# A change to a kernel

A Trainium2 kernel in raw Bass. Each change is traced through the code before it is run; then its result is given, and at the end why.

## The inputs

From the reference program:

~~~python
kernel_name = 'mk_xattn_ffn_d1_seqx_r8_f9c058'
~~~

The reference program's inputs, by name, type and shape:

~~~text
x: float32 [16, 56, 128]
ctx_1024: float32 [16, 1500, 128]
mask_BxSxS2_bf1: bool [16, 56, 1500]
L0_xattn_Wq: float32 [16, 128, 64]
L0_xattn_Wk: float32 [16, 128, 64]
L0_xattn_Wv: float32 [16, 128, 64]
L0_xattn_Wo: float32 [1024, 128]
L0_ffn_ln1_w: float32 [128]
L0_ffn_ln2_w: float32 [128]
L0_ffn_wq: float32 [128, 128]
L0_ffn_wk: float32 [128, 64]
L0_ffn_wv: float32 [128, 64]
L0_ffn_wo: float32 [128, 128]
L0_ffn_router_w: float32 [128, 8]
L0_ffn_w_gate: float32 [8, 128, 448]
L0_ffn_w_up: float32 [8, 128, 448]
L0_ffn_w_down: float32 [8, 448, 128]
~~~

## The kernel

This version passes the check below. Parts that the changes do not touch are left out, as marked.

~~~python
from contextlib import ExitStack
import concourse.bass as bass
from concourse import mybir
ALU = mybir.AluOpType
ACT = mybir.ActivationFunctionType
AX_X = mybir.AxisListType.X
F32 = mybir.dt.float32
F32R = mybir.dt.float32r
BF16 = mybir.dt.bfloat16
I32 = mybir.dt.int32
U8 = mybir.dt.uint8
B, SQ, D = 16, 56, 128
SK = 1500
H, DH = 16, 64
KT = 125
NT = SK // KT
HALF = H // 2 * SQ
COLS = H * SQ
UNITS = 2 * NT
KV = 8
SMALL = 12
HA, DA, E, M = 16, 8, 8, 448
MT = 112
NM = M // MT
RMS_EPS = 1e-6
SCALE_A = float(1.0 / DA ** 0.5)
NP = 6
LAG = 3
PAIRS = B // 2
ROW2 = 64
ROWS = ROW2 + SQ
CH = 500
NCH = SK // CH
HP = H // 2
MAXES = HP * NCH
BIG = 2.0 ** 100
SCALE = float(1.0 / SQ ** 0.5)
LN_EPS = 1e-5
SPLIT_V = 512
MAX_COUNT = (0, 0, 0, 0, 1, 2, 2, 2, 2, 1, 2, 1, 1, 2, 1, 2, 1, 1, 2, 1, 0, 0, 0, 0)
MAX_AT = [range(sum(MAX_COUNT[:u]), sum(MAX_COUNT[:u + 1])) for u in range(UNITS)]
RSQRT_SEED, NEWTON_STEPS = 0x5F3759DF, 3
GSETS = 6
FOLD_AT, DEN_AT, PROJECT_AT, TURN_AT = (1, 2), 8, (9, 11, 12, 14, 16, 17, 19, 21), 21
HEADS_FOLD = 4
HEADS_OUT = 2
def xattn_ffn_kernel(nc: bass.Bass, t, out):
    ctx, cross = ExitStack(), ExitStack()
    with ctx:
        def kept(name, shape, dtype=F32):
            return ctx.enter_context(nc.sbuf_tensor(name, shape, dtype))
        def sb(name, shape, dtype=F32):
            return cross.enter_context(nc.sbuf_tensor(name, shape, dtype))
        def sem(name):
            return ctx.enter_context(nc.semaphore(name))
        x_rows = kept("x_rows", [128, PAIRS, D])
        ident = kept("ident", [128, 128])
        stats = kept("stats", [128, PAIRS, 6])
        moments = kept("moments", [128, PAIRS, 2])
        nrm = kept("nrm", [128, 4, PAIRS])
        attn_w = {n: kept(f"attn_{n}", [D, D]) for n in ("q", "q_turned", "k", "k_turned", "v", "o")}
        router = kept("router", [D, E])
        ln_w = kept("ln_w", [D, 2])
        cos_t, sin_t = kept("cos_t", [D, ROW2]), kept("sin_t", [D, ROW2])
        head_sel = kept("head_sel", [D, HA])
        v_sel = kept("v_sel", [2 * SQ, D])
        ones = sb("ones", [128, 128])
        row_sel = sb("row_sel", [ROW2, COLS])
        pair_sel = sb("pair_sel", [ROW2 + HP, HP, 2 * SQ])
        w_left = sb("w_left", [2 * DH, H, D])
        w_right = sb("w_right", [2 * DH, H, D])
        wq, wv, wk, wo = w_left[0:DH], w_left[DH:2 * DH], w_right[0:DH], w_right[DH:2 * DH]
        a_w = sb("a_w", [D, H, D])
        b_w = sb("b_w", [D, H, D])
        xn = sb("xn", [128, PAIRS, D])
        xnT = sb("xnT", [128, PAIRS, D])
        xq = sb("xq", [D, SQ])
        raw_kT = sb("raw_kT", [D, SK])
        raw_v = sb("raw_v", [KT, NT * D])
        raw_mask = sb("raw_mask", [2 * SQ, SK], U8)
        kT_hi = [sb(f"kT_hi{i}", [D, SK], F32R) for i in range(2)]
# ... lines 82 to 84 left out
        bias_rows = sb("bias_rows", [2 * SQ, SK], BF16)
        bias_k = [sb(f"bias_k{i}", [ROW2 + HP, SK], F32R) for i in range(2)]
        shift = [sb(f"shift{i}", [ROW2 + HP, COLS], F32R) for i in range(2)]
        q_hi = [sb(f"q_hi{i}", [D, COLS], F32R) for i in range(2)]
        q_lo = [sb(f"q_lo{i}", [D, COLS], F32R) for i in range(2)]
        masked = [sb(f"masked{i}", [2 * SQ, CH], BF16) for i in range(2)]
        max_part = sb("max_part", [2 * SQ, HP, NCH])
        max_all = sb("max_all", [2 * SQ, HP])
        p = [sb(f"p{i}", [KT, HALF]) for i in range(NP)]
        p_hi = [sb(f"p_hi{i}", [KT, HALF], F32R) for i in range(NP)]
# ... lines 95 to 142 left out
        def bank(name):
            return ctx.enter_context(nc.psum_tensor(name, [128, 512], F32))
        scores = [bank(f"scores{i}") for i in range(2)]
        outT = [bank(f"outT{i}") for i in range(2)]
        maxs = [bank(f"maxs{i}") for i in range(2)]
        misc = [bank(f"misc{i}") for i in range(2)]
        s_x = sem("s_x")
        s_wqk, s_wvo, s_const = sem("s_wqk"), sem("s_wvo"), sem("s_const")
# ... lines 151 to 161 left out
        s_xq, s_q, s_q_hi, s_q_lo = sem("s_xq"), sem("s_q"), sem("s_q_hi"), sem("s_q_lo")
        s_max, s_max_used, s_max_all = sem("s_max"), sem("s_max_used"), sem("s_max_all")
        s_max_seen = sem("s_max_seen")
        s_maxT, s_shift = sem("s_maxT"), sem("s_shift")
        s_scores, s_p, s_p_lo = sem("s_scores"), sem("s_p"), sem("s_p_lo")
        s_pv = sem("s_pv")
# ... lines 168 to 192 left out
        def _(sp):
# ... lines 194 to 199 left out
            for c, name in ((ident, "ident"), (row_sel, "row_sel")):
                sp.dma_start(c[:], t[name]).then_inc(s_const, 16)
            sp.dma_start(pair_sel[ROW2:ROW2 + HP], t["pair_sel"]).then_inc(s_const, 16)
            def load(b):
                sp.dma_start(raw_kT[:], t["ctxT"][b]).then_inc(s_raw_kT, 16)
                for half in range(2):
                    sp.dma_start(raw_mask[SQ * half:SQ * half + SQ], t["mask"][b]).then_inc(s_raw_mask, 16)
                sp.dma_start(raw_v[:], t["ctx"][b]).then_inc(s_raw_v, 16)
# ... lines 208 to 238 left out
        def _(pe):
            banks = scores + outT
            for which, (w1, w2, loaded) in enumerate(((wq, wk, s_wqk), (wv, wo, s_wvo))):
                pe.wait_ge(loaded, 32)
                for g, bank_ in enumerate(banks):
# ... lines 244 to 247 left out
                                              w2[:, HEADS_FOLD * g + k, :], start=True, stop=True)
                    mm.then_inc(s_fold, 1)
                if not which:
                    pe.wait_ge(s_const, 48)
                    for i in range(PAIRS):
                        pe.wait_ge(s_xn, i + 1)
                        mm = nc.tensor.transpose(maxs[i // 4][:, (i % 4) * D:(i % 4) * D + D], xn[:, i, :], ident[:])
                        if i % 4 == 3:
                            mm.then_inc(s_xT, 1)
            def fold_queries(b, half):
                pe.wait_ge(s_xq, b + 1)
                for k in range(HP):
                    mm = nc.tensor.matmul(misc[half][:, k * SQ:(k + 1) * SQ], a_w[:, HP * half + k, :], xq[:],
                                          start=True, stop=True)
                mm.then_inc(s_q, 1)
            def max_scores(b, q, d, first=False):
                c, r = d // HP, d % HP
                if first and r == 0:
                    pe.wait_ge(s_kT_hi, c + 1)
                if d in (0, HP // 2):
                    pe.wait_ge(s_q_hi, 2 * b + 1 + d // (HP // 2))
                if not (first and d < 2):
                    pe.wait_ge(s_max_used, MAXES * b + d - 1)
                nc.tensor.matmul(maxs[d % 2][0:2 * SQ, 0:CH], q_hi[q][:, r * 2 * SQ:(r + 1) * 2 * SQ],
                                 kT_hi[q][:, c * CH:(c + 1) * CH], start=True, stop=True).then_inc(s_max, 1)
            def turn_maxima(b):
                pe.wait_ge(s_max_all, b + 1)
                nc.tensor.matmul(misc[0][ROW2:ROW2 + HP, 0:2 * SQ], max_all[:], ident[0:2 * SQ, 0:2 * SQ],
                                 start=True, stop=True).then_inc(s_maxT, 1)
            def score(b, q, u, first):
                ks, cs, out_ = slice(u // 2 * KT, u // 2 * KT + KT), slice(u % 2 * HALF, u % 2 * HALF + HALF), \
                    scores[u % 2][0:KT, 0:HALF]
                if first and u == 0:
                    pe.wait_ge(s_kT_lo, NCH)
                    pe.wait_ge(s_q_lo, 2)
                    pe.wait_ge(s_bias_k, NCH)
                if not (first and u < 2):
                    pe.wait_ge(s_p, UNITS * b + u - 1)
                nc.tensor.matmul(out_, kT_hi[q][:, ks], q_hi[q][:, cs], start=True, stop=False)
                nc.tensor.matmul(out_, kT_hi[q][:, ks], q_lo[q][:, cs], start=False, stop=False)
                nc.tensor.matmul(out_, kT_lo[q][:, ks], q_hi[q][:, cs], start=False, stop=False)
                if u == 0:
                    pe.wait_ge(s_shift, b + 1)
                nc.tensor.matmul(out_, bias_k[q][:, ks], shift[q][:, cs], start=False, stop=True).then_inc(s_scores, 1)
            def weigh(b, q, u, first):
                j, half = u // 2, u % 2
                vs, out_ = slice(j * D, (j + 1) * D), outT[half][:, 0:HALF]
                if first and u == 0:
                    pe.wait_ge(s_v_lo, NCH)
                if j == 0 and not first:
                    pe.wait_ge(s_o, 2 * b - 1 + half)
                pe.wait_ge(s_p_lo, UNITS * b + u + 1)
                nc.tensor.matmul(out_, v_hi[q][:, vs], p_hi[u % NP][:], start=(j == 0), stop=False)
                nc.tensor.matmul(out_, v_hi[q][:, vs], p_lo[u % NP][:], start=False, stop=False)
                nc.tensor.matmul(out_, v_lo[q][:, vs], p_hi[u % NP][:], start=False, stop=(j == NT - 1)) \
                    .then_inc(s_pv, 1)
            def denominators(b, q):
                pe.wait_ge(s_sum, UNITS * (b + 1))
                for h in range(H):
                    mm = nc.tensor.matmul(misc[1][ROW2 * q:ROW2 * q + SQ, h:h + 1], sums[q][:, h * SQ:(h + 1) * SQ],
                                          ones[0:KT, 0:1], start=True, stop=True)
                mm.then_inc(s_den, 1)
            def project(pair, g):
                if g == 1:
                    pe.wait_ge(s_inv, 2 * pair + 2)
                elif g > 1:
                    pe.wait_ge(s_y_add, H * pair + HEADS_OUT * (g - 1))
                for k in range(HEADS_OUT):
                    h = HEADS_OUT * g + k
                    mm = nc.tensor.matmul(misc[g % 2][0:ROWS, k * D:(k + 1) * D], o_pair[:, h, 0:ROWS], b_w[:, h, :],
                                          start=True, stop=True)
                mm.then_inc(s_y, 1)
            def step(b, q, pair=0, first=False, last=False):
                for u in range(UNITS):
                    score(b, q, u, first)
                    if u >= LAG:
                        weigh(b, q, u - LAG, first)
                    elif not first:
                        weigh(b - 1, 1 - q, UNITS - LAG + u, False)
                    if not last:
                        if u in FOLD_AT:
                            fold_queries(b + 1, FOLD_AT.index(u))
                        for d in MAX_AT[u]:
                            max_scores(b + 1, 1 - q, d)
                    if u == DEN_AT and not first:
                        denominators(b - 1, 1 - q)
                    if u in PROJECT_AT and q == 0 and not first:
                        project(pair, PROJECT_AT.index(u))
                    if u == TURN_AT and not last:
                        turn_maxima(b + 1)
            pe.wait_ge(s_folded, 2 * len(banks))
            pe.wait_ge(s_xT_used, 2)
            fold_queries(0, 0)
            fold_queries(0, 1)
            for d in range(MAXES):
                max_scores(0, 0, d, first=True)
            pe.wait_ge(s_q_lo, 2)
            turn_maxima(0)
            step(0, 0, first=True)
            with pe.Fori(0, PAIRS - 1) as i:
                step(2 * i + 1, 1)
                step(2 * i + 2, 0, pair=i)
            step(B - 1, 1, last=True)
            for u in range(UNITS - LAG, UNITS):
                weigh(B - 1, 1, u, False)
            denominators(B - 1, 1)
            pe.wait_ge(s_o, 2 * B)
            for g in range(H // HEADS_OUT):
                project(PAIRS - 1, g)
            bank = scores + outT + maxs + misc
            def batch(tile, b):
                return tile[:, ROW2 * b:ROW2 * b + SQ]
            def turn_rows(rows, done, sem_, free=None):
                for i in range(PAIRS):
                    pe.wait_ge(done, i + 1)
                    mm = nc.tensor.transpose(bank[4 + i // 4][:, i % 4 * 128:i % 4 * 128 + 128], rows[:, i, :], ident[:])
                    if i % 4 == 3:
                        mm.then_inc(sem_, 1)
# ... lines 366 to 375 left out
            for b in range(B):
                if b % 4 == 0 and b >= 8:
                    pe.wait_ge(s_v_sb, b // 4 - 1)
                mm = nc.tensor.matmul(bank[6 + b // 4 % 2][0:2 * SQ, b % 4 * D:b % 4 * D + D],
# ... lines 380 to 383 left out
            def attend(i):
                if i < 2:
                    pe.wait_ge(s_rope, 12)
                    pe.wait_ge(s_cast, 2)
                else:
                    pe.wait_ge(s_att_sub, i - 1)
                for h in range(2):
                    b = 2 * i + h
                    pe.wait_ge(s_kh, b + 1)
                    for c in range(2):
                        o = bank[2 * (i % 2) + c][ROW2 * h:ROW2 * h + SQ, 0:HALF]
                        nc.tensor.matmul(o, batch(qT, b), k_heads[b % 4][:, HP * c:HP * (c + 1), :],
                                         start=True, stop=False)
                        mm = nc.tensor.matmul(o, ident_b[:], causal[:, c * HALF:(c + 1) * HALF], start=False, stop=True)
                mm.then_inc(s_att, 1)
            def turn_attention(i):
                pe.wait_ge(s_att_exp, i + 1)
                if i:
                    pe.wait_ge(s_attT_sb, 2 * i)
                for hp in range(HA // 2):
                    mm = nc.tensor.transpose(bank[4 + hp // 4][0:2 * SQ, hp % 4 * ROWS:hp % 4 * ROWS + ROWS],
                                             att[i % 3][0:ROWS, 2 * hp:2 * hp + 2, :], ident[0:ROWS, 0:ROWS])
                mm.then_inc(s_attT, 1)
            def weigh_values(i):
                pe.wait_ge(s_attT_sb, 2 * (i + 1))
                pe.wait_ge(s_v_sb, 4)
                if i:
                    pe.wait_ge(s_ao_sb, i)
                for hp in range(HA // 2):
                    for h in range(2):
                        mm = nc.tensor.matmul(bank[6][ROW2 * h:ROW2 * h + SQ, 16 * hp:16 * hp + 16],
                                              attT[i % 2][:, hp, ROW2 * h:ROW2 * h + SQ],
                                              v_heads[:, 2 * i + h, 16 * hp:16 * hp + 16], start=True, stop=True)
                mm.then_inc(s_ao, 1)
            def turn_output(i):
                pe.wait_ge(s_ao_sb, i + 1)
                if i:
                    pe.wait_ge(s_z, i)
                nc.tensor.transpose(bank[7][:, 0:ROWS], ao[i % 2][0:ROWS, :], ident[0:ROWS, 0:ROWS]).then_inc(s_aoT, 1)
            def project_output(i):
                pe.wait_ge(s_aoT_sb, i + 1)
                nc.tensor.matmul(bank[7][0:ROWS, 128:256], aoT[i % 2][:], attn_w["o"][:], start=True, stop=True) \
                    .then_inc(s_wo, 1)
# ... lines 427 to 448 left out
            def columns(tile, half):
                return tile[:, half * 512:half * 512 + 512].rearrange("p (b n) -> p b n", n=ROW2)[:, :, 0:SQ]
            def spread_gates(e, half):
                pe.wait_ge(s_gT_lo, 2)
                if 2 * e + half >= 1:
                    pe.wait_ge(s_gc_sb, 2 * e + half)
                nc.tensor.matmul(bank[6][0:MT, 0:HALF], expert_sel[:, e, 0:MT], columns(gateT_hi, half),
                                 start=True, stop=False)
                nc.tensor.matmul(bank[6][0:MT, 0:HALF], expert_sel[:, e, 0:MT], columns(gateT_lo, half),
                                 start=False, stop=True).then_inc(s_gc, 1)
# ... lines 459 to 476 left out
            def down(n):
                e, half, m = n // (2 * NM), n // NM % 2, n % NM
                pe.wait_ge(s_act_lo, n + 1)
                o = bank[4 + half][:, 0:HALF]
                first, last = e == 0 and m == 0, e == E - 1 and m == NM - 1
                nc.tensor.matmul(o, down_hi[e % 2][:, m, :], act_hi[n % 3][:], start=first, stop=False)
                nc.tensor.matmul(o, down_hi[e % 2][:, m, :], act_lo[n % 3][:], start=False, stop=False)
                nc.tensor.matmul(o, down_lo[e % 2][:, m, :], act_hi[n % 3][:], start=False, stop=last) \
                    .then_inc(s_down, 1)
            steps = E * 2 * NM
# ... lines 487 to 498 left out
        def _(act):
            banks = scores + outT
            for which, w in enumerate((a_w, b_w)):
                for g, bank_ in enumerate(banks):
                    act.wait_ge(s_fold, len(banks) * which + g + 1)
                    nc.scalar.copy(w[:, HEADS_FOLD * g:HEADS_FOLD * (g + 1), :], bank_[:]).then_inc(s_folded, 1)
            def split_keys(b, q, c):
                if c == 0:
                    act.wait_ge(s_raw_kT, 16 * (b + 1))
                nc.scalar.copy(kT_hi[q][:, c * CH:(c + 1) * CH], raw_kT[:, c * CH:(c + 1) * CH]).then_inc(s_kT_hi, 1)
            def split_values(b, q, c):
                if c == 0:
                    act.wait_ge(s_raw_v, 16 * (b + 1))
                nc.scalar.copy(v_hi[q][:, c * SPLIT_V:(c + 1) * SPLIT_V], raw_v[:, c * SPLIT_V:(c + 1) * SPLIT_V]) \
                    .then_inc(s_v_hi, 1)
            def mask_rows(b, c):
                if c == 0:
                    act.wait_ge(s_raw_mask, 32 * (b + 1))
                nc.scalar.activation(bias_rows[:, c * CH:(c + 1) * CH], raw_mask[:, c * CH:(c + 1) * CH], ACT.Copy,
                                     bias=-BIG, scale=BIG).then_inc(s_bias_rows, 1)
            def mask_keys(b, q, c, first=False):
                if first and c == 0:
                    act.wait_ge(s_gset, GSETS)
                nc.scalar.activation(bias_k[q][0:SQ, c * CH:(c + 1) * CH], raw_mask[0:SQ, c * CH:(c + 1) * CH],
                                     ACT.Copy, bias=-BIG, scale=BIG).then_inc(s_bias_k, 1)
            def take_queries(b, q, half, first=False):
                if first:
                    act.wait_ge(s_q, 2 * b + half + 1)
                nc.scalar.copy(q_hi[q][:, half * HALF:(half + 1) * HALF], misc[half][:, 0:HALF]).then_inc(s_q_hi, 1)
            def exponentials(b, u, first):
                act.wait_ge(s_scores, UNITS * b + u + 1)
                nc.scalar.activation(p_hi[u % NP][:], scores[u % 2][0:KT, 0:HALF], ACT.Exp, scale=SCALE)
                if not (first and u < NP):
                    act.wait_ge(s_sum, UNITS * b + u - NP + 1)
                nc.scalar.activation(p[u % NP][:], scores[u % 2][0:KT, 0:HALF], ACT.Exp, scale=SCALE).then_inc(s_p, 1)
            def take_output(b, q, half):
                act.wait_ge(s_pv, UNITS * b + UNITS - 1 + half)
                nc.scalar.copy(o_pair[:, HP * half:HP * (half + 1), ROW2 * q:ROW2 * q + SQ],
                               outT[half][:, 0:HALF].rearrange("p (h n) -> p h n", h=HP)).then_inc(s_o, 1)
            def step(b, q, first=False, last=False):
                n = 1 - q
                for u in range(UNITS):
                    exponentials(b, u, first)
                    if u in (LAG - 1, LAG) and not first:
                        take_output(b - 1, n, u - LAG + 1)
                    if last:
                        continue
                    if u in (0, 5, 7):
                        split_keys(b + 1, n, (0, 5, 7).index(u))
                    if u in (3, 4):
                        take_queries(b + 1, n, u - 3)
                    if u in (1, 6, 8):
                        mask_rows(b + 1, (1, 6, 8).index(u))
                    if u in (9, 10, 11):
                        mask_keys(b + 1, n, u - 9)
                    if u in (13, 15, 17):
                        split_values(b + 1, n, (u - 13) // 2)
            for c in range(NCH):
                split_keys(0, 0, c)
            for half in range(2):
                take_queries(0, 0, half, first=True)
            for c in range(NCH):
                mask_rows(0, c)
            for c in range(NCH):
                mask_keys(0, 0, c, first=True)
            for c in range(NCH):
                split_values(0, 0, c)
            step(0, 0, first=True)
            with act.Fori(0, PAIRS - 1) as i:
                step(2 * i + 1, 1)
                step(2 * i + 2, 0)
            step(B - 1, 1, last=True)
            for half in range(2):
                take_output(B - 1, 1, half)
            bank = scores + outT + maxs + misc
            act.wait_ge(s_mixed, 48)
            nc.scalar.copy(causal[:], causal_f[:]).then_inc(s_cast, 1)
            nc.scalar.copy(ident_b[:], ident[0:SQ, 0:SQ]).then_inc(s_cast, 1)
            nc.scalar.copy(expert_sel[:], expert_sel_f[:]).then_inc(s_cast, 1)
            act.wait_ge(s_hT_sb, 2)
            for c in range(2):
                nc.scalar.copy(hT_twice[:, :, SQ * c:SQ * c + SQ],
                               hT[:].rearrange("p (b n) -> p b n", n=ROW2)[:, :, 0:SQ]).then_inc(s_twice, 1)
            def exponentials_a(i):
                act.wait_ge(s_att_sub, i + 1)
                nc.scalar.activation(att[i % 3][0:ROWS], att[i % 3][0:ROWS], ACT.Exp, scale=SCALE_A).then_inc(s_att_exp, 1)
            def take_attT(i):
                act.wait_ge(s_attT, i + 1)
                if i >= 2:
                    act.wait_ge(s_ao, i - 1)
                for c in range(2):
                    nc.scalar.copy(attT[i % 2][:, 4 * c:4 * c + 4, :],
                                   bank[4 + c][0:2 * SQ, 0:4 * ROWS].rearrange("p (h n) -> p h n", h=4)) \
                        .then_inc(s_attT_sb, 1)
            def take_aoT(i):
                act.wait_ge(s_aoT, i + 1)
                if i >= 2:
                    act.wait_ge(s_wo, i - 1)
                nc.scalar.copy(aoT[i % 2][:], bank[7][:, 0:ROWS]).then_inc(s_aoT_sb, 1)
# ... lines 598 to 613 left out
            def split_expert(e):
                act.wait_ge(s_up_raw[e % 2], 16 * (e // 2 + 1))
                act.wait_ge(s_down_raw[e % 2], 16 * (e // 2 + 1))
                if e >= 2:
                    act.wait_ge(s_down, 2 * NM * (e - 1))
                for k in range(2):
                    nc.scalar.copy(up_hi[e % 2][:, k, :], up_raw[e % 2][:, k, :]).then_inc(s_w_hi, 1)
                nc.scalar.copy(down_hi[e % 2][:], down_raw[e % 2][:]).then_inc(s_w_hi, 1)
            def take_gates(e, half):
                n = 2 * e + half
                act.wait_ge(s_gc, n + 1)
                if n >= 2:
                    act.wait_ge(s_upw, NM * (n - 1))
                nc.scalar.copy(gate_cols[n % 2][:], bank[6][0:MT, 0:HALF]).then_inc(s_gc_sb, 1)
            def silu_of(n):
                act.wait_ge(s_gate, n + 1)
                if n >= 3:
                    act.wait_ge(s_actf, n - 2)
                nc.scalar.activation(silu[n % 3][:], bank[n % 2][0:MT, 0:HALF], ACT.Silu).then_inc(s_silu, 1)
            def high(n):
                act.wait_ge(s_actf, n + 1)
                if n >= 3:
                    act.wait_ge(s_down, n - 2)
                nc.scalar.copy(act_hi[n % 3][:], act_f[n % 3][:]).then_inc(s_act_hi, 1)
# ... lines 638 to 640 left out
            for n in range(steps + 1):
                if n < steps:
                    if n % NM == 0:
                        take_gates(n // (2 * NM), n // NM % 2)
                    silu_of(n)
                    if n % (2 * NM) == 3 and 1 <= n // (2 * NM) < E - 1:
                        split_expert(n // (2 * NM) + 1)
                if n >= 1:
# ... lines 649 to 654 left out
        def _(dve):
# ... lines 656 to 659 left out
            def link(ins):
                chain[0] += 1
                ins.then_inc(s_ln, 1)
                dve.wait_ge(s_ln, chain[0])
            def rsqrt(v, y, a):
                vi, yi, ai = (z.bitcast(I32) for z in (v, y, a))
                link(nc.vector.tensor_scalar(ai, vi, 1, None, ALU.logical_shift_right))
                link(nc.vector.tensor_scalar(yi, ai, -1, RSQRT_SEED, ALU.mult, ALU.add))
                for _ in range(NEWTON_STEPS):
                    link(nc.vector.scalar_tensor_tensor(out=a, in0=y, scalar=-0.5, in1=y, op0=ALU.mult, op1=ALU.mult))
                    link(nc.vector.tensor_tensor(a, a, v, ALU.mult))
                    link(nc.vector.scalar_tensor_tensor(out=y, in0=a, scalar=1.5, in1=y, op0=ALU.add, op1=ALU.mult))
            dve.wait_ge(s_x, 32)
            for i in range(PAIRS):
                last = nc.vector.bn_stats(stats[:, i, :], x_rows[:, i, :])
            link(last)
            for i in range(PAIRS):
                last = nc.vector.bn_aggr(moments[:, i, :], stats[:, i, :])
            link(last)
            var, rstd = nrm[:, 0, :], nrm[:, 1, :]
            link(nc.vector.tensor_scalar(var, moments[:, :, 1], LN_EPS, None, ALU.add))
            rsqrt(var, rstd, nrm[:, 2, :])
            for i in range(PAIRS):
                nc.vector.tensor_scalar(xn[:, i, :], x_rows[:, i, :], moments[:, i, 0:1], nrm[:, 1, i:i + 1],
                                        ALU.subtract, ALU.mult).then_inc(s_xn, 1)
            for half in range(2):
                dve.wait_ge(s_xT, half + 1)
                nc.vector.tensor_copy(xnT[:, 4 * half:4 * half + 4, :], maxs[half][:]).then_inc(s_xT_used, 1)
            dve.wait_ge(s_const, 48)
            for q in range(2):
                nc.vector.tensor_copy(shift[q][0:ROW2, :], row_sel[:]).then_inc(s_shset, 1)
            def pick_queries(b, pair, half, first=False):
                if first:
                    dve.wait_ge(s_xT_used, 2)
                nc.vector.tensor_copy(xq[:], xnT[:, bass.ds(pair, 1), ROW2 * half:ROW2 * half + SQ]
                                      .rearrange("p o n -> p (o n)")).then_inc(s_xq, 1)
            def split_queries(b, q, half, first=False):
                if first:
                    dve.wait_ge(s_q_hi, half + 1)
                nc.vector.tensor_tensor(q_lo[q][:, half * HALF:(half + 1) * HALF], misc[half][:, 0:HALF],
                                        q_hi[q][:, half * HALF:(half + 1) * HALF], ALU.subtract).then_inc(s_q_lo, 1)
            def take_maxima(b, d, first=False):
                c, r = d // HP, d % HP
                if first:
                    dve.wait_ge(s_max, d + 1)
                    dve.wait_ge(s_bias_rows, NCH)
                    if d > 1:
                        dve.wait_ge(s_max_used, d - 1)
                nc.vector.tensor_tensor_reduce(out=masked[d % 2][:], in0=maxs[d % 2][0:2 * SQ, 0:CH],
                                               in1=bias_rows[:, c * CH:(c + 1) * CH], scale=1.0, scalar=-BIG / 2,
                                               op0=ALU.add, op1=ALU.max, accum_out=max_part[:, r, c:c + 1]) \
                    .then_inc(s_max_used, 1)
            def join_maxima(b):
                dve.wait_ge(s_max_used, MAXES * (b + 1))
                nc.vector.tensor_reduce(max_all[:], max_part[:], AX_X, ALU.max).then_inc(s_max_all, 1)
            def shift_rows(b, q, first=False):
                dve.wait_ge(s_maxT, b + 1)
                nc.vector.tensor_tensor(
                    shift[q][ROW2:ROW2 + HP, :].rearrange("p (r n) -> p r n", r=HP), pair_sel[ROW2:ROW2 + HP],
                    misc[0][ROW2:ROW2 + HP, 0:2 * SQ].unsqueeze(1).to_broadcast([HP, HP, 2 * SQ]), ALU.mult) \
                    .then_inc(s_shift, 1)
            def split_probabilities(b, u, first):
                dve.wait_ge(s_p, UNITS * b + u + 1)
                nc.vector.tensor_tensor(p_lo[u % NP][:], p[u % NP][:], p_hi[u % NP][:], ALU.subtract) \
                    .then_inc(s_p_lo, 1)
            def invert(b, q, last=False):
                if last:
                    dve.wait_ge(s_den, b + 1)
                rows = slice(ROW2 * q, ROW2 * q + SQ)
                nc.vector.reciprocal(inv[rows, :], misc[1][rows, 0:H]).then_inc(s_inv, 1)
            def add_heads(pair, g, last=False):
                rows = x_rows[0:ROWS, bass.ds(pair, 1), :].rearrange("p o n -> p (o n)")
                if last:
                    dve.wait_ge(s_y, H // HEADS_OUT * pair + g + 1)
                for k in range(HEADS_OUT):
                    h = HEADS_OUT * g + k
                    if h == 0:
                        dve.wait_ge(s_inv, 2 * (pair + 1))
                    else:
                        dve.wait_ge(s_y_add, H * pair + h)
                    ins = nc.vector.scalar_tensor_tensor(
                        out=rows if h == H - 1 else y_rows[0:ROWS, :], in0=misc[g % 2][0:ROWS, k * D:(k + 1) * D],
                        scalar=inv[0:ROWS, h:h + 1], in1=y_rows[0:ROWS, :] if h else rows,
                        op0=ALU.mult, op1=ALU.add)
                    ins.then_inc(s_y_add, 1)
            def step(b, q, pair=0, next_pair=0, first=False, last=False):
                n = 1 - q
                for u in range(UNITS):
                    if u == 0 and not last:
                        pick_queries(b + 1, next_pair, n)
                    chunks = MAX_AT[u - 1] if u and not last else []
                    if chunks:
                        dve.wait_ge(s_max, MAXES * (b + 1) + chunks[-1] + 1)
                        dve.sem_inc(s_max_seen, 1)
                    for d in chunks:
                        take_maxima(b + 1, d)
                    split_probabilities(b, u, first)
                    if not first:
                        if u == DEN_AT + 1:
                            invert(b - 1, n)
                        if u - 1 in PROJECT_AT and q == 0:
                            add_heads(pair, PROJECT_AT.index(u - 1))
                    if last:
                        continue
                    if u in (4, 5):
                        split_queries(b + 1, n, u - 4)
                    if u == TURN_AT - 1:
                        join_maxima(b + 1)
                    if u == TURN_AT + 1:
                        shift_rows(b + 1, n)
            pick_queries(0, 0, 0, first=True)
            for half in range(2):
                split_queries(0, 0, half, first=True)
            for d in range(MAXES):
                take_maxima(0, d, first=True)
            join_maxima(0)
            shift_rows(0, 0)
            step(0, 0, next_pair=0, first=True)
            with dve.Fori(0, PAIRS - 1) as i:
                step(2 * i + 1, 1, pair=i, next_pair=i + 1)
                step(2 * i + 2, 0, pair=i, next_pair=i + 1)
            step(B - 1, 1, pair=PAIRS - 1, last=True)
            invert(B - 1, 1, last=True)
            for g in range(H // HEADS_OUT):
                add_heads(PAIRS - 1, g, last=True)
            bank = scores + outT + maxs + misc
            chained = [0]
            def then(ins, *more):
                for x in (ins, *more):
                    chained[0] += 1
                    x.then_inc(s_step, 1)
                dve.wait_ge(s_step, chained[0])
            link = then
            mean_sq, inv_rms = nrm[:, 2, :], nrm[:, 3, :]
            def rmsnorm(sem_):
                for i in range(PAIRS):
                    then(nc.vector.tensor_tensor_reduce(out=junk[:], in0=z[:, i, :], in1=z[:, i, :], scale=1.0,
                                                        scalar=0.0, op0=ALU.mult, op1=ALU.add,
                                                        accum_out=nrm[:, 2, i:i + 1]))
                then(nc.vector.tensor_scalar(mean_sq, mean_sq, 1.0 / D, RMS_EPS, ALU.mult, ALU.add))
                rsqrt2(mean_sq, inv_rms, nrm[:, 0, :])
                for i in range(PAIRS):
                    nc.vector.tensor_scalar(zn[:, i, :], z[:, i, :], nrm[:, 3, i:i + 1], None, ALU.mult).then_inc(sem_, 1)
            def rsqrt2(v, y, a):
                vi, yi, ai = (w.bitcast(I32) for w in (v, y, a))
                then(nc.vector.tensor_scalar(ai, vi, 1, None, ALU.logical_shift_right))
                then(nc.vector.tensor_scalar(yi, ai, -1, RSQRT_SEED, ALU.mult, ALU.add))
                for _ in range(NEWTON_STEPS):
                    then(nc.vector.scalar_tensor_tensor(out=a, in0=y, scalar=-0.5, in1=y, op0=ALU.mult, op1=ALU.mult))
                    then(nc.vector.tensor_tensor(a, a, v, ALU.mult))
                    then(nc.vector.scalar_tensor_tensor(out=y, in0=a, scalar=1.5, in1=y, op0=ALU.add, op1=ALU.mult))
            dve.wait_ge(s_y_add, H * PAIRS)
            for c in range(2):
# ... lines 813 to 820 left out
            then(*[nc.vector.tensor_scalar(z[:, i, :], x_rows[:, i, :], moments[:, i, 0:1], nrm[:, 1, i:i + 1],
                                           ALU.subtract, ALU.mult) for i in range(PAIRS)])
            rmsnorm(s_zn)
            def take_turned(which, done, sem_):
                for c in range(2):
                    dve.wait_ge(done, c + 1)
                    nc.vector.tensor_scalar(hT[:, 512 * c:512 * c + 512], bank[4 + c][:], ln_w[:, which:which + 1], None,
                                            ALU.mult).then_inc(sem_, 1)
            dve.wait_ge(s_small, 16 * SMALL)
            take_turned(0, s_hT, s_hT_sb)
            rope = 0
            for c in range(2):
                for k, dst in enumerate((qT, kT)):
                    dve.wait_ge(s_qk, 4 * c + 2 * k + 2)
                    for o, table, src in ((turn_a, cos_t, bank[2 * k]), (turn_b, sin_t, bank[2 * k + 1])):
                        if rope:
                            dve.wait_ge(s_rope, rope)
                        nc.vector.tensor_tensor(o[:].rearrange("p (b n) -> p b n", n=ROW2),
                                                src[:].rearrange("p (b n) -> p b n", n=ROW2),
                                                table[:].unsqueeze(1).to_broadcast([D, 8, ROW2]), ALU.mult) \
                            .then_inc(s_rope, 1)
                        rope += 1
# ... lines 843 to 846 left out
            for g in range(B // 4):
                dve.wait_ge(s_v, g + 1)
                nc.vector.tensor_tensor(v_heads[:, 4 * g:4 * g + 4, :],
                                        bank[6 + g % 2][0:2 * SQ, :].rearrange("p (b n) -> p b n", b=4),
                                        v_sel[:].unsqueeze(1).to_broadcast([2 * SQ, 4, D]), ALU.mult).then_inc(s_v_sb, 1)
            def subtract_max(i):
                dve.wait_ge(s_att, i + 1)
                s_ = [bank[2 * (i % 2) + c][0:ROWS, 0:HALF].rearrange("p (h n) -> p h n", h=HP) for c in range(2)]
                then(*[nc.vector.tensor_reduce(att_max[0:ROWS, i, HP * c:HP * c + HP], s_[c], AX_X, ALU.max)
                       for c in range(2)])
                if i >= 3:
                    dve.wait_ge(s_attT, i - 2)
                for c in range(2):
                    ins = nc.vector.tensor_tensor(
                        att[i % 3][0:ROWS, HP * c:HP * c + HP, :], s_[c],
                        att_max[0:ROWS, i, HP * c:HP * c + HP].unsqueeze(2).to_broadcast([ROWS, HP, SQ]), ALU.subtract)
                ins.then_inc(s_att_sub, 1)
            def sum_attention(i):
                dve.wait_ge(s_att_exp, i + 1)
                then(nc.vector.tensor_reduce(att_den[0:ROWS, i, :], att[i % 3][0:ROWS], AX_X, ALU.add))
                then(nc.vector.reciprocal(att_inv[0:ROWS, i, :], att_den[0:ROWS, i, :]))
            def take_ao(i):
                dve.wait_ge(s_ao, i + 1)
                if i >= 2:
                    dve.wait_ge(s_aoT, i - 1)
                nc.vector.tensor_tensor(ao[i % 2][0:ROWS, :].rearrange("p (h d) -> p h d", h=HA),
                                        bank[6][0:ROWS, 0:D].rearrange("p (h d) -> p h d", h=HA),
                                        att_inv[0:ROWS, i, :].unsqueeze(2).to_broadcast([ROWS, HA, DA]), ALU.mult) \
                    .then_inc(s_ao_sb, 1)
            def add_attention(i):
                dve.wait_ge(s_wo, i + 1)
                nc.vector.tensor_tensor(z[0:ROWS, i, :], bank[7][0:ROWS, 128:256], z[0:ROWS, i, :], ALU.add) \
                    .then_inc(s_z, 1)
# ... lines 880 to 897 left out
            R = [ROWS, PAIRS, E]
            then(nc.vector.tensor_reduce(gate_max[0:ROWS], logits, AX_X, ALU.max))
            nc.vector.tensor_tensor(gates[0:ROWS], logits, gate_max[0:ROWS].unsqueeze(2).to_broadcast(R),
                                    ALU.subtract).then_inc(s_lmax, 1)
            dve.wait_ge(s_lexp, 1)
            dve.wait_ge(s_mixed, 48)
            R4 = [ROWS, PAIRS, E, E]
            mine = gates[0:ROWS].unsqueeze(3).to_broadcast(R4)
            others = gates[0:ROWS].unsqueeze(2).to_broadcast(R4)
            then(nc.vector.tensor_tensor(above[0:ROWS], others, mine, ALU.is_gt),
                 nc.vector.tensor_tensor(same[0:ROWS], others, mine, ALU.is_equal))
            then(nc.vector.tensor_tensor(same[0:ROWS], same[0:ROWS],
                                         rank_tri[0:ROWS].unsqueeze(1).to_broadcast(R4), ALU.mult))
            then(nc.vector.tensor_tensor(above[0:ROWS], above[0:ROWS], same[0:ROWS], ALU.add))
            then(nc.vector.tensor_reduce(rank[0:ROWS], above[0:ROWS], AX_X, ALU.add))
            then(nc.vector.scalar_tensor_tensor(out=rank[0:ROWS], in0=rank[0:ROWS], scalar=1.5, in1=gates[0:ROWS],
                                                op0=ALU.is_lt, op1=ALU.mult))
            then(nc.vector.tensor_reduce(gate_sum[0:ROWS], rank[0:ROWS], AX_X, ALU.add))
            then(nc.vector.reciprocal(gate_sum[0:ROWS], gate_sum[0:ROWS]))
            nc.vector.tensor_tensor(gates[0:ROWS], rank[0:ROWS], gate_sum[0:ROWS].unsqueeze(2).to_broadcast(R),
                                    ALU.mult).then_inc(s_gates, 1)
            for c in range(2):
                dve.wait_ge(s_gT_hi, c + 1)
# ... lines 921 to 928 left out
            for n in range(steps + 1):
                if n < steps:
                    dve.wait_ge(s_up, n + 1)
                    dve.wait_ge(s_gc_sb, n // NM + 1)
                    nc.vector.tensor_tensor(up[n % 3][:], bank[2 + n % 2][0:MT, 0:HALF], gate_cols[n // NM % 2][:],
                                            ALU.mult).then_inc(s_upw, 1)
                    dve.wait_ge(s_upw, n + 1)
                    dve.wait_ge(s_silu, n + 1)
                    if n >= 3:
                        dve.wait_ge(s_act_lo, n - 2)
                    nc.vector.tensor_tensor(act_f[n % 3][:], up[n % 3][:], silu[n % 3][:], ALU.mult).then_inc(s_actf, 1)
            for i in range(PAIRS):
                dve.wait_ge(s_moe, i + 1)
# ... lines 942 to 945 left out
        def _(pool):
            for q in range(2):
                nc.gpsimd.memset(bias_k[q][0:ROW2, :].bitcast(F32), 0.0).then_inc(s_gset, 1)
                nc.gpsimd.memset(bias_k[q][ROW2:ROW2 + HP, :].bitcast(F32), 1.0).then_inc(s_gset, 1)
            pool.wait_ge(s_gset, GSETS - 2)
            nc.gpsimd.memset(o_pair[:], 0.0).then_inc(s_gset, 1)
            nc.gpsimd.memset(inv[:], 0.0).then_inc(s_gset, 1)
            def split_values(b, q, c):
                pool.wait_ge(s_v_hi, NCH * b + c + 1)
                cs = slice(c * SPLIT_V, (c + 1) * SPLIT_V)
                nc.gpsimd.tensor_tensor(v_lo[q][:, cs], raw_v[:, cs], v_hi[q][:, cs], ALU.subtract).then_inc(s_v_lo, 1)
            def split_keys(b, q, c):
                pool.wait_ge(s_kT_hi, NCH * b + c + 1)
                nc.gpsimd.tensor_tensor(kT_lo[q][:, c * CH:(c + 1) * CH], raw_kT[:, c * CH:(c + 1) * CH],
                                        kT_hi[q][:, c * CH:(c + 1) * CH], ALU.subtract).then_inc(s_kT_lo, 1)
            def sum_probabilities(b, q, u):
                acc = sums[q][:, u % 2 * HALF:u % 2 * HALF + HALF]
                pool.wait_ge(s_p, UNITS * b + u + 1)
                if u < 2:
                    nc.gpsimd.tensor_tensor(acc, zeros[:], p[u % NP][:], ALU.add).then_inc(s_sum, 1)
                else:
                    pool.wait_ge(s_sum, UNITS * b + u - 1)
                    nc.gpsimd.tensor_tensor(acc, acc, p[u % NP][:], ALU.add).then_inc(s_sum, 1)
            def step(b, q, last=False):
                for u in range(UNITS):
                    sum_probabilities(b, q, u)
                    if u in (7, 9, 11) and not last:
                        split_keys(b + 1, 1 - q, (u - 7) // 2)
                    if u in (14, 16, 18) and not last:
                        split_values(b + 1, 1 - q, (u - 14) // 2)
            for c in range(NCH):
# ... lines 977 to 981 left out
            with pool.Fori(0, PAIRS - 1) as i:
                step(2 * i + 1, 1)
                step(2 * i + 2, 0)
            step(B - 1, 1, last=True)
            pool.wait_ge(s_rope, 12)
            for b in range(B):
                if b >= 4:
                    pool.wait_ge(s_att, (b - 4) // 2 + 1)
                nc.gpsimd.tensor_tensor(k_heads[b % 4][:],
                                        kT[:, ROW2 * b:ROW2 * b + SQ].unsqueeze(1).to_broadcast([D, HA, SQ]),
                                        head_sel[:].unsqueeze(2).to_broadcast([D, HA, SQ]), ALU.mult).then_inc(s_kh, 1)
            def split_expert(e):
                for k in range(2):
                    pool.wait_ge(s_w_hi, 3 * e + k + 1)
                    nc.gpsimd.tensor_tensor(up_lo[e % 2][:, k, :], up_raw[e % 2][:, k, :], up_hi[e % 2][:, k, :],
                                            ALU.subtract).then_inc(s_w_lo, 1)
                pool.wait_ge(s_w_hi, 3 * e + 3)
                nc.gpsimd.tensor_tensor(down_lo[e % 2][:], down_raw[e % 2][:], down_hi[e % 2][:],
                                        ALU.subtract).then_inc(s_w_lo, 1)
# ... lines 1001 to 1003 left out
            for n in range(steps):
# ... lines 1005 to 1007 left out
                nc.gpsimd.tensor_tensor(act_lo[n % 3][:], act_f[n % 3][:], act_hi[n % 3][:], ALU.subtract) \
                    .then_inc(s_act_lo, 1)
                if n % (2 * NM) == 3 and 1 <= n // (2 * NM) < E - 1:
                    split_expert(n // (2 * NM) + 1)
def _constants():
    import numpy as np
    row_sel = np.zeros((ROW2, H, SQ), np.float32)
    row_sel[np.arange(SQ), :, np.arange(SQ)] = 1.0
    pair_sel = np.zeros((HP, HP, 2 * SQ), np.float32)
    pair_sel[np.arange(HP), np.arange(HP)] = -1.0
    place = np.arange(ROW2, dtype=np.float32)[:, None]
    freq = (np.float32(1.0) / np.float32(10000.0) ** (np.arange(0, DA, 2, dtype=np.float32) / np.float32(DA)))
    angle = (place * freq[None, :].astype(np.float32)).astype(np.float32)
    cos = np.tile(np.cos(angle), (1, 2 * HA)).T
    sin = np.tile(np.concatenate([-np.sin(angle), np.sin(angle)], axis=1), (1, HA)).T
# ... lines 1023 to 1027 left out
    return {"cos": cos.astype(np.float32), "sin": sin.astype(np.float32),
            "causal": np.tile(causal, (1, HA)).astype(np.float32), "v_sel": v_sel.reshape(2 * SQ, D),
            "head_sel": np.repeat(np.eye(HA, dtype=np.float32), DA, axis=0), "expert_sel": expert_sel,
            "rank_tri": np.broadcast_to(np.tril(np.ones((E, E), np.float32), -1), (128, E, E)).copy(),
            "ident": np.eye(128, dtype=np.float32), "row_sel": row_sel.reshape(ROW2, COLS), "pair_sel": pair_sel}
def kernel(x, ctx_1024, mask_BxSxS2_bf1, L0_xattn_Wq, L0_xattn_Wk, L0_xattn_Wv, L0_xattn_Wo, L0_ffn_ln1_w,
           L0_ffn_ln2_w, L0_ffn_wq, L0_ffn_wk, L0_ffn_wv, L0_ffn_wo, L0_ffn_router_w, L0_ffn_w_gate, L0_ffn_w_up,
# ... lines 1035 to 1064 left out
    t = {n: nc.dram_tensor(f"in_{n}", a.shape, mybir.dt.from_np(a.dtype), kind="ExternalInput").ap()
         for n, a in arrays.items()}
    out = nc.dram_tensor("out", (B, SQ, D), F32, kind="ExternalOutput").ap()
# ... lines 1068 to 1071 left out
~~~

## The check

Each version is built for the chip and then run in the instruction-level simulator with its race detector on. The run must end, and the outputs must be finite and agree with the reference within bounds. A version can fail by a data race, a semaphore race, a deadlock, NaN or inf, wrong values, a read of memory that it has not written, or a refusal by the build. The simulator fills memory that was never written with NaN and refuses most reads of bytes that still belong to an earlier tile.

## Change 1, to the kernel above

~~~diff
--- before.py
+++ after.py
@@ -37,7 +37,7 @@
 SCALE = float(1.0 / SQ ** 0.5)
 LN_EPS = 1e-5
 SPLIT_V = 512
-MAX_COUNT = (0, 0, 0, 0, 1, 2, 2, 2, 2, 1, 2, 1, 1, 2, 1, 2, 1, 1, 2, 1, 0, 0, 0, 0)
+MAX_COUNT = (0, 0, 0, 0, 0, 2, 2, 2, 2, 2, 1, 2, 1, 1, 2, 1, 2, 1, 1, 2, 0, 0, 0, 0)
 MAX_AT = [range(sum(MAX_COUNT[:u]), sum(MAX_COUNT[:u + 1])) for u in range(UNITS)]
 RSQRT_SEED, NEWTON_STEPS = 0x5F3759DF, 3
 GSETS = 6
@@ -286,8 +286,8 @@
                 nc.tensor.matmul(out_, kT_hi[q][:, ks], q_hi[q][:, cs], start=True, stop=False)
                 nc.tensor.matmul(out_, kT_hi[q][:, ks], q_lo[q][:, cs], start=False, stop=False)
                 nc.tensor.matmul(out_, kT_lo[q][:, ks], q_hi[q][:, cs], start=False, stop=False)
-                if u == 0:
-                    pe.wait_ge(s_shift, b + 1)
+                if u < 2:
+                    pe.wait_ge(s_shift, 2 * b + u + 1)
                 nc.tensor.matmul(out_, bias_k[q][:, ks], shift[q][:, cs], start=False, stop=True).then_inc(s_scores, 1)
             def weigh(b, q, u, first):
                 j, half = u // 2, u % 2
@@ -539,16 +539,16 @@
                 n = 1 - q
                 for u in range(UNITS):
                     exponentials(b, u, first)
-                    if u in (LAG - 1, LAG) and not first:
-                        take_output(b - 1, n, u - LAG + 1)
+                    if u in (LAG - 2, LAG - 1) and not first:
+                        take_output(b - 1, n, u - LAG + 2)
                     if last:
                         continue
                     if u in (0, 5, 7):
                         split_keys(b + 1, n, (0, 5, 7).index(u))
                     if u in (3, 4):
                         take_queries(b + 1, n, u - 3)
-                    if u in (1, 6, 8):
-                        mask_rows(b + 1, (1, 6, 8).index(u))
+                    if u in (0, 6, 8):
+                        mask_rows(b + 1, (0, 6, 8).index(u))
                     if u in (9, 10, 11):
                         mask_keys(b + 1, n, u - 9)
                     if u in (13, 15, 17):
@@ -712,12 +712,14 @@
             def join_maxima(b):
                 dve.wait_ge(s_max_used, MAXES * (b + 1))
                 nc.vector.tensor_reduce(max_all[:], max_part[:], AX_X, ALU.max).then_inc(s_max_all, 1)
-            def shift_rows(b, q, first=False):
+            def shift_rows(b, q):
                 dve.wait_ge(s_maxT, b + 1)
-                nc.vector.tensor_tensor(
-                    shift[q][ROW2:ROW2 + HP, :].rearrange("p (r n) -> p r n", r=HP), pair_sel[ROW2:ROW2 + HP],
-                    misc[0][ROW2:ROW2 + HP, 0:2 * SQ].unsqueeze(1).to_broadcast([HP, HP, 2 * SQ]), ALU.mult) \
-                    .then_inc(s_shift, 1)
+                for half in range(2):
+                    nc.vector.tensor_tensor(
+                        shift[q][ROW2:ROW2 + HP, half * HALF:half * HALF + HALF].rearrange("p (r n) -> p r n", n=2 * SQ),
+                        pair_sel[ROW2:ROW2 + HP, HP // 2 * half:HP // 2 * (half + 1)],
+                        misc[0][ROW2:ROW2 + HP, 0:2 * SQ].unsqueeze(1).to_broadcast([HP, HP // 2, 2 * SQ]), ALU.mult) \
+                        .then_inc(s_shift, 1)
             def split_probabilities(b, u, first):
                 dve.wait_ge(s_p, UNITS * b + u + 1)
                 nc.vector.tensor_tensor(p_lo[u % NP][:], p[u % NP][:], p_hi[u % NP][:], ALU.subtract) \
@@ -747,13 +749,14 @@
                 for u in range(UNITS):
                     if u == 0 and not last:
                         pick_queries(b + 1, next_pair, n)
-                    chunks = MAX_AT[u - 1] if u and not last else []
-                    if chunks:
-                        dve.wait_ge(s_max, MAXES * (b + 1) + chunks[-1] + 1)
+                    split_probabilities(b, u, first)
+                    if MAX_AT[u] and not last:
+                        dve.wait_ge(s_max, MAXES * (b + 1) + MAX_AT[u][-1] + 1)
                         dve.sem_inc(s_max_seen, 1)
-                    for d in chunks:
-                        take_maxima(b + 1, d)
-                    split_probabilities(b, u, first)
+                        for d in MAX_AT[u]:
+                            take_maxima(b + 1, d)
+                    if u == TURN_AT + 1 and not last:
+                        shift_rows(b + 1, n)
                     if not first:
                         if u == DEN_AT + 1:
                             invert(b - 1, n)
@@ -765,8 +768,6 @@
                         split_queries(b + 1, n, u - 4)
                     if u == TURN_AT - 1:
                         join_maxima(b + 1)
-                    if u == TURN_AT + 1:
-                        shift_rows(b + 1, n)
             pick_queries(0, 0, 0, first=True)
             for half in range(2):
                 split_queries(0, 0, half, first=True)
~~~

### Trace

1. The hunks, in the diff's order.
   - `MAX_COUNT`: redistributes the score maxima over the 24 units. It touches `maxs[0..1]`, `s_max`, `s_max_used` and `s_max_seen`.
   - `score`: the `s_shift` wait becomes two waits, at u=0 and u=1, each for 2b+u+1.
   - Scalar `step`: `take_output` moves from u=2,3 to u=1,2 (`outT`, `o_pair`, `s_pv`, `s_o`). `mask_rows` chunk 0 moves from u=1 to u=0 (`raw_mask`, `bias_rows`).
   - `shift_rows`: becomes two half-width writes of `shift[q]` from `pair_sel` and `misc[0]`, with two increments.
   - Vector `step`: `split_probabilities(u)` comes first, then the maxima of `MAX_AT[u]` (before: `MAX_AT[u-1]`), then `shift_rows` at u=22, now ahead of `add_heads`.

2. `MAX_COUNT` has 5 zeros, five 2s (u=5..9), then 1,2,1,1,2,1,2,1,1,2 for u=10..19, then 4 zeros. That is 24 entries with sum 10+14 = 24 = `MAXES` = 8*3. The ranges are u5:{0,1}, u6:{2,3}, u7:{4,5}, u8:{6,7}, u9:{8,9}, u10:{10}, u11:{11,12}, u12:{13}, u13:{14}, u14:{15,16}, u15:{17}, u16:{18,19}, u17:{20}, u18:{21}, u19:{22,23}. All are taken before `join_maxima` at u=20.

3. Can the tensor and Vector queues block each other over maxima? Vector waits for the last score of the group, `MAXES * (b + 1) + MAX_AT[u][-1] + 1`, before taking any. At u=6 that is d=3, whose matmul waits `s_max_used` for takes 0..1, both from Vector u=5. At u=11, d=12 needs take 10, from u=10. At u=19, d=23 needs take 21, from u=18. No group exceeds 2, so score d+1 never needs a take of its own group. `score(u)` needs exponential u-2 and `weigh(u-3)` needs split u-3. Both are behind Vector's position, so there is no cycle.

4. Are the score inputs ready with no direct wait? Tensor u=5 (d=0) waits `s_q_hi` for 2(b+1)+1, given by `take_queries` at Scalar u=3. d=4 at u=7 waits for the half from u=4. `kT_hi` chunk 1 is first read at u=9. There `score(9)` waits `s_p` through exponential 7, and `split_keys` at u=5 stands before that on the FIFO Scalar queue. Chunk 2 is read at u=14 (d=16) and was written at u=7. Closed.

5. Does `take_maxima` see `bias_rows`? Chunk 0 is taken from Vector u=5, after `split_probabilities(5)` waits exponential 5, and `mask_rows` ran at Scalar u=0. Chunk 1 (d=8, u=9) was written at Scalar u=6, chunk 2 (d=16, u=14) at u=8. The moved split now supplies the ordering before the takes.

6. Is chunk 0 of `bias_rows` overwritten too early at Scalar u=0? The last readers were takes 0..7 in the previous step. They precede join, `s_max_all`, `turn_maxima`, `s_maxT`, `shift_rows` and `s_shift`. `score(b,0)` waits `s_shift`, and `exponentials(b, 0)` waits that score before `mask_rows`. The chain closes it, also for b=0 through the prologue.
   The index `(0, 6, 8).index(u)` yields 0,1,2. The wait is `32 * (b + 1)` for the next batch. The SP conditions for loading `raw_mask` are left out. The printed last reader of the old mask is `mask_keys` at Scalar u=11 of the previous step, already past. Scalar u=0 also already waits `s_raw_kT` of the same load.

7. `masked[d % 2]` is rewritten by take d with no wait of its own. Score d waited for takes through d-2, and Vector waits on score d or later. Writes two apart are therefore ordered. PSUM: score d+2 on the same bank waits for take d. For the next batch, d=0 waits 24b-1, which includes take 22 on bank 0, and d=1 waits 24b. Closed.

8. `shift_rows` shapes: 448 columns split with n=112 give r=4. `pair_sel[64:72, 4*half:4*half+4]` is [8,4,112], and the `misc[0]` view broadcasts to [8,4,112]. All operands start at partition 64, with one PSUM input. The output is still F32R through the same kind of instruction. Both callers pass (b, q), so dropping `first` breaks nothing.

9. `s_shift` counts: batch 0 gives 1,2 and the waits are 1,2. Batch 7 raises it from 14 to 16 and the waits are 15,16. Batch 15 waits 31,32. Unit 0 reads columns 0:448, which is the first half; unit 1 reads the second. Later units follow both waits on the same queue.

10. Can `misc[0]` be overwritten while the second half-write still reads it? The next writer is `fold_queries(…, 0)` at tensor u=1. It comes after `score(b,1)`, which waits 2b+2, the second increment. Closed. Overwriting `shift[n]` itself is safe, since its readers were scores of batch b-1, whose exponentials Vector has waited for.

11. `shift_rows` now runs before `add_heads(pair, 7)` at u=22. The former reads `misc[0]`, the latter `misc[1]`, which `project` g=7 wrote at tensor u=21. `add_heads` has no `s_y` wait here; `split_probabilities(22)` reaches back through score 22, issued after that project, and still precedes it. The next writer of `misc[1]` is the fold at u=2, after `weigh(b-1, 23)` waits split 23, which is queued behind `add_heads`. Closed.

12. A subtler dependence is `denominators` at tensor u=8, which writes `misc[1]`, read by `split_queries` half 1 late in Vector u=5. `weigh(5)` only waits split 5, which stands ahead of that read. But `max_scores` d=7 at u=8 precedes `denominators` and waits take 5, done at Vector u=7. The FIFO then covers the read. This would have been the weak spot of the new distribution, and it holds. `project` g=0 at u=9 is later still.

13. `take_output` at u=1 waits `s_pv` = 24(b-1)+23, met by tensor u=1's `weigh` of unit 22. At u=2 it waits for 24b, met by unit 23. Those weighs need only splits of batch b-1, and `score(2)` needs exponential 0, so there is no cycle. Unit 23 writes `outT[1]` while `outT[0]` is read. `weigh(b,0)` at u=3 waits `s_o` for 2b-1, and unit 1 waits for 2b.
    `o_pair` readers of the prior pair ended at tensor u=21 of the even step. Scalar has waited for later scores before its write at u=1. The next projects start at u=9.

14. `s_max_seen` increments per step drop from 16 (u=5..20) to 15 (u=5..19). No printed line waits on it. SP's lines and a few others are left out, so a hidden wait with a fixed count cannot be excluded, but none is shown.

15. Weighing: no fault was found in printed lines. The riskiest accesses are the second-half read of `misc[0]`, closed by `pe.wait_ge(s_shift, 2 * b + u + 1)` at u=1, and the `denominators` write, closed by `pe.wait_ge(s_max_used, MAXES * b + d - 1)` with d=7. The remaining doubt is the unseen SP waits. The forecast is a pass.

Verdict before the run: it passes the check (chance of passing: 88 in 100).

### Result

The version passed the check.

## Why change 1 passed

A near version deadlocked:

~~~text
DeadlockException: Deadlock detected!
simulate(): machine quiescent with 52 timeline(s) still parked — deadlock:
  core 0 I-3082: parked on SemWait { wait: SyncWait { sync_type: semaphore, id: 132, ant_name: Some("s_scores"), wait_mode: sem_ge_imm, wait_value: Some(10), wait_reg: None }, receive_overhead_ns: 8 }
  core 0 I-391: parked on SemWait { wait: SyncWait { sync_type: semaphore, id: 127, ant_name: Some("s_max_used"), wait_mode: sem_ge_imm, wait_value: Some(31), wait_reg: None }, receive_overhead_ns: 29 }
[cut]
~~~

From that version to this one (the hunks that bear on the fault; 6 others are left out):

~~~diff
--- before.py
+++ after.py
@@ -38,5 +38,5 @@
 LN_EPS = 1e-5
 SPLIT_V = 512
-MAX_COUNT = (0, 0, 0, 0, 0, 2, 2, 2, 3, 1, 2, 1, 1, 2, 1, 2, 1, 1, 2, 1, 0, 0, 0, 0)
+MAX_COUNT = (0, 0, 0, 0, 0, 2, 2, 2, 2, 2, 1, 2, 1, 1, 2, 1, 2, 1, 1, 2, 0, 0, 0, 0)
 MAX_AT = [range(sum(MAX_COUNT[:u]), sum(MAX_COUNT[:u + 1])) for u in range(UNITS)]
 RSQRT_SEED, NEWTON_STEPS = 0x5F3759DF, 3
~~~

The easiest place to break is the size of a group of maxima. Vector waits once per unit, `dve.wait_ge(s_max, MAXES * (b + 1) + MAX_AT[u][-1] + 1)`, and only then takes the group. The tensor queue's `pe.wait_ge(s_max_used, MAXES * b + d - 1)` makes score d need takes through d-2. A group of two is safe, because its last score needs only takes of earlier groups. A group of three is not.

The near version's `MAX_COUNT` has 3 at u=8, the group {6, 7, 8}. In the first step Vector must see `s_max` reach 24+8+1 = 33 before take 6. Score d=8 of batch 1 waits for `s_max_used` 24+8-1 = 31, which needs take 6. That is the printed wait value 31. The `s_scores` wait for 10 is likely the exponential of unit 9, starved because the tensor queue stopped in unit 8 after its ninth score.

The passing tuple puts 2 at u=8 and 2 at u=9, so d=8 moves to the next group and take 6 runs first. The rule comes from the code's two waits, with the queues' in-order issue; the message confirms the value. The other edits between the versions do not touch this cycle.

The trace in hindsight. The forecast was right. Step 3 decided it: it tested the last score of each group against `s_max_used` and closed with "No group exceeds 2", exactly the property that the near version lacks. Recounted, the tuple has 24 entries summing to 24, and d=3, 12 and 23 need takes through 1, 10 and 21.



Step 15 names `misc[0]` and the `denominators` write as riskiest; the near run shows the group size was at least as fragile. Steps 6 and 14 rested on left-out SP lines. The pass settles their doubt for the simulator: no hidden wait there hung or raced. A run on the chip is not run.

To carry over. When a schedule of double-buffered work is redistributed and the consumer waits for a whole group before freeing any buffer, check that no group is larger than the two buffers: the group's last producer must not need a release from its own group.
